# A change to a kernel

A Trainium2 kernel in raw Bass. Each change is traced through the code before it is run; then its result is given, and at the end why.

## The inputs

From the reference program:

~~~python
kernel_name = 'mk_macaron_d2_jaxref_r8_c91a48'
~~~

The reference program's inputs, by name, type and shape:

~~~text
L0_attn_x: float32 [2, 1024, 256]
L0_attn_w_qkv: float32 [6144, 256]
L0_attn_w_out: float32 [256, 2048]
L0_ffn_w_gate_up: float32 [2048, 256]
L0_ffn_w_proj: float32 [256, 1024]
L1_attn_W_Q: float32 [256, 256]
L1_attn_W_K: float32 [256, 256]
L1_attn_W_V: float32 [256, 256]
L1_ffn_gate_w: float32 [8, 256]
L1_ffn_gate_b: float32 [8]
L1_ffn_W1: float32 [8, 128, 256]
L1_ffn_W2: float32 [8, 256, 128]
L1_ffn_W3: float32 [8, 128, 256]
L1_ffn_Ws1: float32 [128, 256]
L1_ffn_Ws2: float32 [256, 128]
L1_ffn_Ws3: float32 [128, 256]
~~~

## The kernel

This version passes the check below. Parts that the changes do not touch are left out, as marked.

~~~python
import math
from collections import namedtuple
import numpy as np
import concourse.bass as bass
from concourse import mybir
from concourse.alu_op_type import AluOpType as ALU
B, S, D = 2, 1024, 256
P = 128
TT = S // P
DC = D // P
HALF = 512
NHALF = S // HALF
# ... lines 13 to 25 left out
def shape_tables():
# ... lines 27 to 40 left out
    xpos = np.stack([x.T for x in (cos * scale, sin * scale, cos * down, sin * down)], 1).astype(f).copy()
# ... lines 42 to 49 left out
class Signal:
    def __init__(self, sem, stages, per_pair, per_head, first):
        self.sem, self.stages, self.per_pair, self.per_head, self.first = sem, stages, per_pair, per_head, first
# ... lines 53 to 61 left out
    def in_pair(self, p, i):
        return self.first + p * self.per_pair + i
    def in_head(self, n, i):
        return n * self.per_head + i
def build_program(nc, x, w_qkv, w_out, w_gu, w_proj, W_Q, W_K, W_V, gate_w, gate_b, W1, W2, W3, Ws1, Ws2, Ws3,
# ... lines 67 to 229 left out
    rp_s = sb("rp_s", [P, 2, HALF], f32)
# ... lines 231 to 254 left out
    PHASES = [(b, half) for b in range(B) for half in range(NHALF)]
# ... lines 256 to 260 left out
    END_BANKS = [(4, 6, 7, 5), (4, 2, 3, 5)]
# ... lines 262 to 279 left out
        3: [Side("v", 0, 2, 7, op3)],
        4: [Side("qk", 0, 7, 6, ("qk", 0, 6)), Side(*op4, 7, ("v", 0, 2))],
        5: [Side("v", 0, 3, 7, op4)],
        6: [Side("qk", 1, 0, 6, ("qk", 0, 7)), Side(*op5, 7, ("v", 0, 3))],
        7: [],
        8: [Side("qk", 1, 1, 6, ("qk", 1, 0)), Side(*op6, 7, op5)],
        9: [],
        10: [Side("qk", 1, 2, 6, ("qk", 1, 1)), Side(*op7, 7, op6)],
        11: [],
        12: [Side("qk", 1, 3, 6, ("qk", 1, 2)), Side("op", 0, 0, 7, op7)],
        13: [Side("v", 1, 0, 7, ("op", 0, 0))],
        14: [Side("qk", 1, 4, 6, ("qk", 1, 3)), Side("op", 0, 1, 7, ("v", 1, 0))],
        15: [Side("v", 1, 1, 7, ("op", 0, 1))]}
    SIDES = {}
    SIDES["even"] = {**always,
        11: [Side("wo", 0, 0, 7, op7)],
        12: [Side("qk", 1, 3, 6, ("qk", 1, 2)), Side("op", 0, 0, 7, ("wo", 0, 0))]}
    SIDES["odd"] = {**always,
        1: [Side("w", 1, 1, 7, op2)],
        2: [Side("qk", 0, 6, 6, ("qk", 0, 5)), Side(*op3, 7, ("w", 1, 1))],
        7: [Side("w", 1, 0, 7, op5)],
        8: [Side("qk", 1, 1, 6, ("qk", 1, 0)), Side(*op6, 7, ("w", 1, 0))],
        9: [Side("w", 1, 2, 7, op6)],
        10: [Side("qk", 1, 2, 6, ("qk", 1, 1)), Side(*op7, 7, ("w", 1, 2))]}
    SIDES["first"] = {
        0: [Side("qk", 0, 4, 6, ("v", 0, 0))],
        1: [Side("v", 0, 2, 7, ("v", 0, 1))],
        2: [Side("qk", 0, 5, 6, ("qk", 0, 4))],
        3: [Side("qk", 0, 6, 7, ("v", 0, 2))],
        4: [Side("ln", 1, 0, 6, ("qk", 0, 5))],
        5: [Side("ln", 1, 1, 7, ("qk", 0, 6))],
        6: [Side("v", 0, 3, 6, ("ln", 1, 0))],
        7: [Side("ln", 1, 2, 7, ("ln", 1, 1)), Side("qk", 0, 7, 6, ("v", 0, 3))],
        8: [Side("qk", 1, 0, 7, ("ln", 1, 2))],
        9: [Side("ln", 1, 3, 6, ("qk", 0, 7))],
        10: [Side("qk", 1, 1, 6, ("ln", 1, 3)), Side("v", 1, 0, 7, ("qk", 1, 0))],
        11: [Side("wo", 0, 0, 7, ("v", 1, 0))],
        12: [Side("qk", 1, 2, 6, ("qk", 1, 1)), Side("op", 0, 0, 7, ("wo", 0, 0))],
# ... lines 318 to 323 stand in the diff
    SIDES["last"] = {**{s: [side for side in sides if side.d < 1] for s, sides in always.items()},
        11: [Side("ln", 1, 0, 7, op7)],
        12: [Side("op", 0, 0, 7, ("ln", 1, 0))],
        13: [Side("ln", 1, 1, 7, ("op", 0, 0))],
        14: [Side("op", 0, 1, 7, ("ln", 1, 1))]}
    SIDES["tail"] = {s: [] for s in range(SLOTS)}
    SIDES["tail"].update({
        0: [Side(*op2, 6, ("qk", -1, 7))], 1: [Side(*op3, 7, op1)],
        4: [Side(*op4, 6, op2)], 5: [Side(*op5, 7, op3)],
        8: [Side(*op6, 6, op4)], 9: [Side(*op7, 7, op5)]})
    TAIL = 10
    XN_TILES, XN_AHEAD = {2: (0,), 5: (3,)}, {3: (1,), 4: (2,)}
    LN_SIDE = {"first": (1, 1), "last": (0, 2), "tail": (0, 2)}
    NP = B * PAIRS
    def block_done(s, body):
        done = {11: (0, 0), 15: (1, 0), 3: (2, -1), 7: (3, -1)}.get(s)
        return done if done and (body != "first" or done[1] == 0) and (body != "tail" or done[1] < 0) else None
    def pv_part(s):
        return (s - PV_LAG, 0) if s >= PV_LAG else (s - PV_LAG + SLOTS, -1)
    def body_of(p):
        return {0: "first", 1: "second", NP - 1: "last", NP: "tail"}.get(p, "odd" if p % B else "even")
    def has_slots(body):
        return body != "tail"
    def has_before(body):
        return body != "first"
    from contextlib import ExitStack
    ctx = ExitStack()
    with ctx:
        def signal(name, per_b=0, per_pair=0, stages=1, per_head=0, first=0):
            parts = [(per_b // stages, per_b // stages)] * stages if isinstance(per_b, int) else per_b
            return Signal(ctx.enter_context(nc.semaphore(name)), parts, per_pair, per_head, first)
        two_banks = [ctx.enter_context(nc.psum_tensor(f"banks{i}", [P, 2 * HALF], f32)) for i in range(4)]
        bank = [two_banks[i // 2][:, (i % 2) * HALF:(i % 2 + 1) * HALF] for i in range(8)]
        consts_in = signal("consts_in")
        QUANT = [(0, 0, NG_GU // 2), (0, NG_GU // 2, NG_GU), (1, 0, NG_P)]
        w_in, w_abs, w_bf16, w_scaled, quant_step = (
            [signal(f"{n}{i}") for i in range(len(QUANT))] for n in ("w_in", "w_abs", "w_bf16", "w_scaled", "quant_step"))
        N_QUANT = 6
# ... lines 362 to 366 left out
        x_out = signal("x_out")
        x_added = signal("x_added", X_STAGES, SLOTS, first=B * TT)
        N_LN_STEPS = 6
        ln_stats, ln_step = signal("ln_stats", NLN * TT, stages=NLN), signal("ln_step", NLN * NHALF * N_LN_STEPS, stages=NLN)
        ln_var, ln_rstd = signal("ln_var", NLN * NHALF, stages=NLN), signal("ln_rstd", NLN * NHALF, stages=NLN)
        ln_shift = signal("ln_shift", NHALF)
        xn_ready = signal("xn_ready", NLN * TT, stages=NLN)
        xT_psum, xT_hi_done, xT_done = (signal(n, NLN * NHALF * DC, stages=NLN) for n in ("xT_psum", "xT_hi_done", "xT_done"))
        gate_ready, up_ready, silu_done, h_ready, h_hi_done, h_sq_done = (
            signal(n, per_head=NS) for n in ("gate_ready", "up_ready", "silu_done", "h_ready", "h_hi_done", "h_sq_done"))
        h_lo_pool, h_lo_done = signal("h_lo_pool"), signal("h_lo_done")
        lo_before_pool, lo_before_vector = (0, N_POOL_LO), (0, NS - N_POOL_LO)
        sq_added = signal("sq_added", per_head=len(PHASES) * (FT - 1))
        down_ready = signal("down_ready", per_head=len(PHASES) * TPH)
        sq_psum, ms_ready, inv_ready = (signal(n, per_head=len(PHASES)) for n in ("sq_psum", "ms_ready", "inv_ready"))
        moe_in = [signal(f"moe_in{i}") for i in range(2)]
        mo_wT, mo_whi, mo_wlo = signal("mo_wT"), signal("mo_whi"), signal("mo_wlo")
        lgT_psum, lgT_copied = signal("lgT_psum", 2 * NHALF, stages=2), signal("lgT_copied", 2 * NHALF, stages=2)
        mo_logits, router_step, router_exp = (signal(n, 2 * c, stages=2) for n, c in (("mo_logits", 1), ("router_step", 20), ("router_exp", 1)))
        mo_gate, mo_up, mo_silu, mo_h_ready, mo_hi_done, mo_lo_done = (
            signal(n, per_head=QUARTERS * NX) for n in ("mo_gate", "mo_up", "mo_silu", "mo_h_ready", "mo_hi_done", "mo_lo_done"))
        mo_down = signal("mo_down", per_head=2 * QUARTERS * NX)
        l_squared, l_step, l_psum, l_rooted = (signal(n) for n in ("l_squared", "l_step", "l_psum", "l_rooted"))
        ret_in, tables_in = signal("ret_in"), signal("tables_in")
        r_hi_done, r_lo_done = signal("r_hi_done"), signal("r_lo_done")
        r_even_ready, r_odd_ready, r_sine_odd, r_cosine_odd, r_sine_even, r_cosine_even, r_even, r_odd = (
            signal(n, 4) for n in ("r_even_ready", "r_odd_ready", "r_sine_odd", "r_cosine_odd", "r_sine_even", "r_cosine_even", "r_even", "r_odd"))
        r_qhi, r_qlo = signal("r_qhi", 8), signal("r_qlo", 8)
        r_v_ready, r_vhi, r_vlo = (signal(n, TT) for n in ("r_v_ready", "r_vhi", "r_vlo"))
        RS = TPH + 2 * TPH
        r_s_ready, r_decayed, r_athi, r_atlo = (signal(n, RS) for n in ("r_s_ready", "r_decayed", "r_athi", "r_atlo"))
        r_out = signal("r_out", TT)
        rope_in = signal("rope_in")
        a_in = [signal(f"a_in{m}", per_head=16) for m in range(3)]
        o_in = signal("o_in", per_head=16)
        w_all_in = [signal(f"w_all_in{m}") for m in range(3)]
        w_squared, w_norm_psum, w_norm_made, w_root_made, w_scales = (
            signal(n) for n in ("w_squared", "w_norm_psum", "w_norm_made", "w_root_made", "w_scales"))
        N_SCALES = 4
# ... lines 406 to 411 stand in the diff
        s_ready, max_done, bias_done, exp_done, ph_done = (
            signal(n, 0, SLOTS) for n in ("s_ready", "max_done", "bias_done", "exp_done", "ph_done"))
        pl_done = signal("pl_done", 0, SLOTS)
        pt_in = [signal(f"pt_in{i}", 0, 2 * 16 * BLOCKS) for i in range(4)]
        pv_done, rinv_done = signal("pv_done", 0, 4 * BLOCKS), signal("rinv_done", 0, BLOCKS)
        o_hi_done, o_lo_done = signal("o_hi_done", 0, BLOCKS), signal("o_lo_done", 0, BLOCKS)
        op_psum = signal("op_psum", 0, 8)
        SETUP_GU = [(c, r0) for r0 in range(0, 2 * FT, 4) for c in range(DC)]
        SETUP_BANK = [2, 3, 4, 5]
        GU_BY_V = (5, 7)
        N_GU = len(SETUP_GU)
        N_WP = FT // 2
        N_GU_ACT, N_GU_V = N_GU - len(GU_BY_V), len(GU_BY_V)
        SQ_FIRST, SQ_AT = 2, [(1, 0), (1, 1), (1, 2), (1, 3), (1, 4), (2, 0), (2, 1), (2, 2), (2, 3), (2, 4)]
        N_SETUP_ACT, N_SETUP_V = 1 + N_GU_ACT + N_WP // 2, N_GU_V + N_WP // 2
        N_ROUTER = 20
        LN_GROUPS = NHALF * DC
        UPS = ([(0, 0), (1, 0), (0, 1), (1, 1), (2, 0), (2, 1), (0, 2), (1, 2), (2, 2), (0, 3), (1, 3), (2, 3)]
               + [(e, c) for e in (3, 4, 5) for c in range(QUARTERS)]
               + [(e, c) for h in range(B) for e in (6, 7, 8) for c in (2 * h, 2 * h + 1)])
        up_no = {u: i for i, u in enumerate(UPS)}
        NU = len(UPS)
        DOWNS = ([(0, 0), (1, 0), (0, 1), (1, 1), (2, 0), (2, 1), (0, 2), (0, 3), (1, 2), (1, 3), (2, 2), (2, 3)] + UPS[12:])
        down_no = {d: i for i, d in enumerate(DOWNS)}
        FIRST_DOWN, TWO_DOWNS = 6, (18, 22, 26, 28)
        downs_after, at_down = [], 0
        for i in range(NU):
            count = 0 if i < FIRST_DOWN else 2 if i in TWO_DOWNS else 1
            downs_after.append(range(at_down, at_down + count))
            at_down += count
        TRAILING = range(at_down, NU)
        LATE_DOWNS = [downs_after[i][1] for i in TWO_DOWNS]
        down_bank = [6 if n in LATE_DOWNS else 2 if n == NU - 1 else 4 for n in range(NU)]
        down_before = [max([k for k in range(n) if down_bank[k] == down_bank[n]], default=None) for n in range(NU)]
        WEIGHTS_AFTER = {0: 2, 7: 3, 13: 4, 15: 5, 17: 6, 20: 7, 24: 8}
        LAST_OF_FIRST = down_no[NX - 1, 1]
        LN_AFTER = next(i for i in range(NU) if LAST_OF_FIRST in downs_after[i])
        assert LN_AFTER + 4 < NU
        assert sorted(DOWNS) == sorted(UPS)
# ... lines 451 to 459 left out
        def _(sp):
# ... lines 461 to 516 left out
            for p in range(NP):
                n = p // B
                for z in range(SLOTS):
# ... lines 520 to 526 left out
                    if p % B and z in (3, 9, 11) and n + 2 < PAIRS:
                        i = (3, 9, 11).index(z)
# ... lines 529 to 559 left out
        def _(pool):
# ... lines 561 to 565 left out
            def ffn(f, l):
# ... lines 567 to 570 left out
                def sum_squares(s):
# ... lines 572 to 576 left out
                    elif phase >= 2:
# ... lines 578 to 598 left out
                    if ht:
                        sum_squares(s)
                    if phase == 2 and ht == 4:
                        rsqrt_ln(0, l + 1, 0)
                    if (f, phase, ht) == (1, 1, 4):
                        pool.wait_ge(l_step.sem, 5)
                        nc.gpsimd.tensor_tensor(l_root[:], l_norm[:], neg_half[:, 0:3], ALU.pow).then_inc(l_rooted.sem, 1)
                if f == 0:
                    rsqrt_ln(1, l + 1, 0)
                rsqrt_rms(len(PHASES) - 1)
            def rope_sine(j, c, order=QKO):
                half = order[j % 4] % 2
                pool.wait_ge(rope_shift.sem, c(rope_shift, 2 * (j + 1)))
                nc.gpsimd.tensor_tensor(rp_b[:, j % 2, :], rp_s[:, j % 2, :], rope[:, 1, half * HALF:(half + 1) * HALF],
                                        ALU.mult).then_inc(rope_b.sem, 1)
            def rope_lo(j, c):
                r, k = j // 4, QKO[j % 4]
                cols = slice(k % 2 * HALF, (k % 2 + 1) * HALF)
                pool.wait_ge(qk_hi.sem, c(qk_hi, j + 1))
                nc.gpsimd.tensor_tensor(QK_lo[:, r, k // 2, cols], rp_q[:, j % 2, :], QK_hi[:, r, k // 2, cols],
                                        ALU.subtract).then_inc(qk_lo.sem, 1)
            def attention_pair(body, base):
                def of(sig, i, d=0):
                    return sig.in_pair(base + d, i)
                def of_head(sig, i, d=0):
                    return sig.in_head((base + d) // B, i)
                def probs_lo(z, d):
                    k = ((base + d) * SLOTS + z) % 3
                    pool.wait_ge(ph_done.sem, of(ph_done, z + 1, d))
                    nc.gpsimd.tensor_tensor(Pl[:, z % 4, :], Pm[:, k, :], Ph[:, z % 4, :], ALU.subtract).then_inc(pl_done.sem, 1)
                def sides_of(s):
                    if s >= 0:
                        return [side for side in SIDES[body][s] if side.name == "qk"]
                    if has_before(body):
                        return [side._replace(d=side.d - 1) for side in SIDES[body_of(base - 1)][s + SLOTS] if side.name == "qk"]
                    return []
                for s in range(SLOTS if has_slots(body) else 1):
                    if has_slots(body):
# ... lines 637 to 649 stand in the diff
                            rope_lo(3, of)
                        for side in sides_of(s - 3) if body != "first" or s < SLOTS - 1 else []:
                            rope_lo(side.i, lambda sig, i, d=side.d: of(sig, i, d))
                    if body == "last" and s == 8:
                        rsqrt_ln(0, 2, 0)
            def attention():
                pool.wait_ge(rope_in.sem, 16)
                def pre(sig, i):
                    return sig.in_pair(0, i)
                for j in range(4):
                    if j >= 2:
                        pool.wait_ge(rope_sum.sem, pre(rope_sum, j - 1))
                    if j == 3:
                        rsqrt_ln(1, 1, 1)
                    rope_sine(j, pre, PRE_QKO)
                attention_pair("first", 0)
                attention_pair("second", 1)
                for p in range(2, NP - 1):
                    attention_pair("odd" if p % B else "even", p)
                attention_pair("last", NP - 1)
                attention_pair("tail", NP)
            def experts(m, l):
                rsqrt_ln(1, l, 0)
                rsqrt_ln(1, l, 1)
                for i, (e, c) in enumerate(UPS):
                    slot = (m * NX + e) % LAG
                    pool.wait_ge(mo_hi_done.sem, mo_hi_done.in_head(m, i + 1))
                    nc.gpsimd.tensor_tensor(mT_lo[:, slot, c, :], mo_h[:, i % 2, :], mT_hi[:, slot, c, :],
                                            ALU.subtract).then_inc(mo_lo_done.sem, 1)
                    if m == 0 and i == LN_AFTER:
                        rsqrt_ln(0, l + 1, 0)
                        rsqrt_ln(0, l + 1, 1)
            def rotation(b, groups):
                for g in groups:
                    m, half = RET_QK[g]
                    cols = slice(half * HALF, (half + 1) * HALF)
                    pool.wait_ge(r_cosine_even.sem, r_cosine_even.at(b, g + 1))
                    nc.gpsimd.tensor_tensor(rot[:, g % 2, 0, :], rot[:, g % 2, 0, :], rot[:, g % 2, 1, :], ALU.subtract).then_inc(r_even.sem, 1)
                    for n, (which, chunk) in enumerate(((2, 1), (0, 0))):
# ... lines 689 to 715 left out
        def _(act):
            copy = ACT.Copy
# ... lines 718 to 720 left out
            def bf16_of(i):
                nc.scalar.activation(of_part(q_w, i), of_part(raw, i), copy).then_inc(w_bf16[i].sem, 1)
            def scaled(i):
                act.wait_ge(quant_step[i].sem, 2)
                to, scale = of_part(q_scaled, i), of_part(q_scale, i)
                nc.scalar.activation(to, scale.unsqueeze(2).broadcast_to([P, scale.shape[1], GROUP]), copy).then_inc(w_scaled[i].sem, 1)
# ... lines 727 to 732 left out
            nc.scalar.activation(identb[:], ident[:], copy).then_inc(identb_made.sem, 1)
            scaled(1)
            def ln_hi_part(b, l, half, c, src):
                act.wait_ge(xT_psum.sem, xT_psum.at(b, l * LN_GROUPS + half * DC + c + 1))
                nc.scalar.activation(x16[:, b, c, half, 0, :], src, copy).then_inc(xT_hi_done.sem, 1)
# ... lines 738 to 741 left out
            nc.scalar.activation(gwT[:].rearrange("p c e -> p (c e)"), bank[0][:, 0:DC * NE], copy).then_inc(setup_copied.sem, 1)
# ... lines 743 to 747 left out
            for i, (c, r0) in enumerate(SETUP_GU):
# ... lines 749 to 759 left out
                nc.scalar.activation(WguT[:, c, r0 * P:(r0 + 4) * P], bank[SETUP_BANK[i % 4]],
                                     copy).then_inc(setup_copied.sem, 1)
            def down_weights(i):
                act.wait_ge(setup_T.sem, 1 + N_GU + i + 1)
                nc.scalar.activation(WpT[:, 2 * i:2 * i + 2, :].rearrange("p a d -> p (a d)"), bank[4 + i], copy).then_inc(setup_copied.sem, 1)
            def ffn(f, l):
# ... lines 766 to 770 left out
                def hi(s):
                    act.wait_ge(h_ready.sem, h_ready.in_head(f, s + 1))
                    nc.scalar.activation(hT_hi[:, s // FT % NHALF, s % FT, :], ff_h[:, s % 3, :], copy).then_inc(h_hi_done.sem, 1)
                def square(s):
                    phase, ht = s // FT, s % FT
                    if ht > 2:
                        act.wait_ge(sq_added.sem, sq_added.in_head(f, phase * (FT - 1) + ht - 2))
                    elif ht and phase:
                        act.wait_ge(sq_added.sem, sq_added.in_head(f, phase * (FT - 1)))
                    to = ff_sq[:, s % 2, :] if ht else sq_sum[:, phase % NHALF, 0, :]
                    nc.scalar.activation(to, ff_h[:, s % 3, :], ACT.Square).then_inc(h_sq_done.sem, 1)
                for s in range(NS):
                    phase, ht = s // FT, s % FT
                    if (f, s) == (0, 6):
                        down_weights(1)
                        down_weights(3)
                    if (f, s) == (0, 4):
                        ln_hi(0, l, 1)
                    silu(s)
                    if (f, s) == (0, 0):
                        scaled(2)
                    if s:
                        hi(s - 1)
                        square(s - 1)
                    if f and s == 5:
                        ln_hi(0, l, 1)
                    if f == 0 and (phase, ht) in SQ_AT:
                        weights_squared(SQ_FIRST + SQ_AT.index((phase, ht)))
                    if phase in (1, 2) and ht == 6:
                        ln_hi(1, l, phase - 1)
                    if phase == 3 and ht in (3, 7):
                        ln_hi(0, l + 1, ht // 4)
                hi(NS - 1)
                square(NS - 1)
                if f == 0:
                    for i in range(3):
                        weights_hi(W_ORDER[i], bank[i], w_psum.in_head(0, i + 1))
                else:
                    expert_weights_hi(0)
                    expert_weights_hi(1)
            def weights_hi(m, src, ready):
                act.wait_ge(w_psum.sem, ready)
                act.wait_ge(w_scales.sem, N_SCALES)
                nc.scalar.activation(aT_hi[:, m].rearrange("p c o -> p (c o)"), src, copy,
                                     scale=w_inv[:, m:m + 1]).then_inc(w_hi_done.sem, 1)
# ... lines 816 to 823 stand in the diff
                r, k = j // 4, order[j % 4]
                act.wait_ge(rope_sum.sem, summed)
                nc.scalar.activation(QK_hi[:, r, k // 2, k % 2 * HALF:(k % 2 + 1) * HALF], rp_q[:, j % 2, :],
                                     copy).then_inc(qk_hi.sem, 1)
            def attention_pair(body, base):
                def of(sig, i, d=0):
                    return sig.in_pair(base + d, i)
                def of_head(sig, i, d=0):
                    return sig.in_head((base + d) // B, i)
                def exponentials(z):
                    act.wait_ge(bias_done.sem, of(bias_done, z + 1))
                    k = (base * SLOTS + z) % 3
                    if z >= 3:
                        act.wait_ge(pl_done.sem, of(pl_done, z - 2))
                    elif has_before(body):
                        act.wait_ge(pl_done.sem, of(pl_done, z - 2 + SLOTS, -1))
                    nc.scalar.activation(Pm[:, k, :], two_banks[z % 2][:], ACT.Exp, bias=nbias[:, z:z + 1],
                                         scale=s_scale[:], accum_out=rsum[:, z:z + 1]).then_inc(exp_done.sem, 1)
                def probs_hi(z):
                    act.wait_ge(exp_done.sem, of(exp_done, z + 1))
                    if z >= 4:
                        act.wait_ge(pt_in[z % 4].sem, of(pt_in[z % 4], 32 * (z // 4)))
                    elif has_before(body):
                        act.wait_ge(pt_in[z % 4].sem, of(pt_in[z % 4], 32 * BLOCKS, -1))
                    nc.scalar.activation(Ph[:, z % 4, :], Pm[:, (base * SLOTS + z) % 3, :], copy).then_inc(ph_done.sem, 1)
                def out_hi(w, d):
                    act.wait_ge(pv_done.sem, of(pv_done, 4 * w + 4, d))
                    if w:
                        act.wait_ge(op_psum.sem, of(op_psum, 2 * w, d))
                    elif has_before(body):
                        act.wait_ge(op_psum.sem, of(op_psum, 8, d - 1))
                    nc.scalar.activation(O_hi[:], bank[4 + w % 2], copy).then_inc(o_hi_done.sem, 1)
                def norm_squares(k):
                    act.wait_ge(moe_in[k % 2].sem, 48 * (k // 2 + 1))
                    raw = moe_raw[:, k % 2]
                    if k < NX:
                        nc.scalar.activation(raw[:, 0:2, :], raw[:, 0:2, :], ACT.Square, accum_out=l_sq[:, 0, k:k + 1]).then_inc(l_squared.sem, 1)
                        nc.scalar.activation(raw[:, 2, :], raw[:, 2, :], ACT.Square, accum_out=l_sq[:, 1, k:k + 1]).then_inc(l_squared.sem, 1)
                    else:
                        nc.scalar.activation(raw, raw, ACT.Square, accum_out=l_sq_r[:, k - NX:k - NX + 1]).then_inc(l_squared.sem, 1)
                def side_work(side):
# ... lines 865 to 871 stand in the diff
                        values_hi((base + side.d) % 2, side.i, src, of(v_psum, side.i + 1, side.d))
                    elif side.name == "ln":
                        of_x, l = LN_SIDE[body]
                        ln_hi_part(of_x, l, side.i // DC, side.i % DC, src)
                    elif side.name == "wo":
                        act.wait_ge(wo_psum.sem, of_head(wo_psum, 1))
                        nc.scalar.activation(oT_hi[:].rearrange("p r d -> p (r d)"), src, copy,
                                             scale=w_back[:, 2:3]).then_inc(wo_hi_done.sem, 1)
                def sides_of(s):
                    if s >= 0:
                        return [side for side in SIDES[body][s] if side.name == "qk"]
                    if has_before(body):
                        return [side._replace(d=side.d - 1) for side in SIDES[body_of(base - 1)][s + SLOTS] if side.name == "qk"]
                    return []
                for s in range(SLOTS if has_slots(body) else TAIL):
                    if block_done(s, body):
                        out_hi(*block_done(s, body))
                    if has_slots(body):
                        exponentials(s)
                    if body == "first" and s == 1:
                        rope_hi(3, of(rope_sum, 4))
                    for side in SIDES[body][s]:
                        side_work(side)
                    if has_slots(body):
                        for side in sides_of(s - 2):
                            rope_hi(side.i, of(rope_sum, side.i + 1, side.d))
                        probs_hi(s)
                    if body == "even" and s in (7, 9) and base - 2 + (s - 7) // 2 < N_NORM_LOADS:
                        norm_squares(base - 2 + (s - 7) // 2)
            def attention():
                def pre(sig, i):
                    return sig.in_pair(0, i)
                nc.scalar.activation(rinv[:, 0:1], ident[:, 0:1], ACT.Exp)
                rope_shift_step(0, bank[3], pre(qk_psum, 1))
                rope_shift_step(1, bank[0], pre(qk_psum, 2))
                act.wait_ge(rope_b.sem, pre(rope_b, 1))
                rope_shift_step(2, bank[4], pre(qk_psum, 3))
                rope_hi(0, pre(rope_sum, 1), PRE_QKO)
# ... lines 910 to 914 left out
                rope_shift_step(3, bank[5], pre(qk_psum, 4))
                attention_pair("first", 0)
# ... lines 917 to 921 left out
            def expert_weights_hi(q):
# ... lines 923 to 925 left out
                nc.scalar.activation(w13_hi[q % LAG][:].rearrange("p a c i -> p (a c i)"), bank[6], copy,
                                     scale=l_inv[:, 0:1]).then_inc(mo_whi.sem, 1)
                act.wait_ge(mo_wT.sem, 2 * q + 2)
                nc.scalar.activation(w2_hi[q % LAG][:], bank[7][:, 0:D], copy, scale=l_inv[:, 1:2]).then_inc(mo_whi.sem, 1)
            def experts(m, l):
                q0 = m * NX
                def silu_hi(i):
# ... lines 933 to 938 left out
                    nc.scalar.activation(mT_hi[:, (q0 + e) % LAG, c, :], mo_h[:, i % 2, :], copy).then_inc(mo_hi_done.sem, 1)
                def logits_copy(b):
                    if b:
                        act.wait_ge(mo_logits.sem, mo_logits.at(b - 1, m + 1))
                    for half in range(NHALF):
                        act.wait_ge(lgT_psum.sem, lgT_psum.at(b, m * NHALF + half + 1))
                        nc.scalar.activation(lgT[:, half * HALF:(half + 1) * HALF], bank[4 + 2 * b + half][0:NE, :], copy,
# ... lines 946 to 949 left out
                for i in range(NU):
# ... lines 951 to 963 left out
                    if m == 0 and i in (14, 19, 22):
                        retention_weights_hi((14, 19, 22).index(i))
                if m == 0:
                    ln_hi(0, l + 1, 1)
            def retention_weights_hi(part):
                act.wait_ge(ret_in.sem, 16 * 3)
                if part == 2:
                    nc.scalar.activation(r_hi[:, part], r_raw[:, part], copy, scale=l_inv[:, 2:3]).then_inc(r_hi_done.sem, 1)
                    return
                raw = r_raw[:, part].rearrange("p c (i two) -> p c i two", two=2)
                for odd in range(2):
                    nc.scalar.activation(r_hi[:, part, :, odd * P:(odd + 1) * P], raw[:, :, :, odd], copy,
                                         scale=l_inv[:, 2:3]).then_inc(r_hi_done.sem, 1)
            def rotation(b, groups):
                for g in groups:
                    m, half = RET_QK[g]
                    for n, (which, chunk, sig) in enumerate(((2, 1, r_odd), (0, 0, r_even))):
                        act.wait_ge(sig.sem, sig.at(b, g + 1))
                        nc.scalar.activation(rq_hi[:, m, chunk, half * HALF:(half + 1) * HALF], rot[:, g % 2, which, :],
                                             copy).then_inc(r_qhi.sem, 1)
            def retention(b, l):
                def v_hi(t):
                    act.wait_ge(r_v_ready.sem, r_v_ready.at(b, t + 1))
                    nc.scalar.activation(rv_hi[:, t, :], bank[4 + t % 4][:, 0:D], copy).then_inc(r_vhi.sem, 1)
# ... lines 988 to 1004 left out
                for i, (nh, mt, c0) in enumerate(RET_STEPS):
# ... lines 1006 to 1012 left out
                    nc.scalar.activation(at_hi[:, mt, c0:], ra_[:, i % 4, c0:], copy).then_inc(r_athi.sem, 1)
# ... lines 1014 to 1028 left out
        def _(dve):
# ... lines 1030 to 1059 left out
            def ln_lo_part(b, l, half, c, src):
                dve.wait_ge(xT_hi_done.sem, xT_hi_done.at(b, l * LN_GROUPS + half * DC + c + 1))
                nc.vector.tensor_tensor(x16[:, b, c, half, 1, :], src, x16[:, b, c, half, 0, :], ALU.subtract).then_inc(xT_done.sem, 1)
# ... lines 1063 to 1170 left out
            def ffn(f, l):
# ... lines 1172 to 1189 left out
                def add(phase, j):
                    b, half = PHASES[phase]
                    t = half * TPH + j
                    src = bank[END_BANKS[f][j] if phase == len(PHASES) - 1 else 4 + j % 2]
                    dve.wait_ge(inv_ready.sem, inv_ready.in_head(f, phase + 1))
                    dve.wait_ge(down_ready.sem, down_ready.in_head(f, phase * TPH + j + 1))
                    nc.vector.scalar_tensor_tensor(X[:, b, t, :], src[:, 0:D], inv05[:, t:t + 1], X[:, b, t, :],
                                                   ALU.mult, ALU.add).then_inc(x_added.sem, 1)
                    ln_statistics(b, l + 1, t)
                for s in range(NS):
# ... lines 1200 to 1214 left out
                    if phase:
# ... lines 1216 to 1221 left out
                        if ht in (4, 5, 7):
                            add(phase - 1, (4, 5, 7).index(ht))
# ... lines 1224 to 1278 left out
                    add(len(PHASES) - 1, j)
                    if f and j == 1:
                        expert_weights_lo(1)
                    if f == 0 and j == 1:
                        ln_normalise(1, l + 1, 0)
            def weights_lo(m, src, ready):
                dve.wait_ge(w_hi_done.sem, ready)
                nc.vector.scalar_tensor_tensor(aT_lo[:, m].rearrange("p c o -> p (c o)"), src, w_inv[:, m:m + 1],
                                               aT_hi[:, m].rearrange("p c o -> p (c o)"), ALU.mult,
                                               ALU.subtract).then_inc(w_lo_done.sem, 1)
            def values_lo(k, i, src, ready):
                dve.wait_ge(v_hi_done.sem, ready)
                to, of = (x[:, k, 2 * i:2 * i + 2, :].rearrange("p t o -> p (t o)") for x in (V_lo, V_hi))
                nc.vector.tensor_tensor(to, src, of, ALU.subtract).then_inc(v_lo_done.sem, 1)
            def rope_cos(j, src, shifted, order=QKO):
                half = order[j % 4] % 2
                dve.wait_ge(rope_shift.sem, shifted)
                nc.vector.tensor_tensor(src, src, rope[:, 0, half * HALF:(half + 1) * HALF], ALU.mult).then_inc(rope_cos_done.sem, 1)
            def rope_add(j, src, c):
                dve.wait_ge(rope_cos_done.sem, c(rope_cos_done, j + 1))
                dve.wait_ge(rope_b.sem, c(rope_b, j + 1))
                nc.vector.tensor_tensor(rp_q[:, j % 2, :], src, rp_b[:, j % 2, :], ALU.add).then_inc(rope_sum.sem, 1)
            def attention_pair(body, base):
                def of(sig, i, d=0):
                    return sig.in_pair(base + d, i)
                def of_head(sig, i, d=0):
                    return sig.in_head((base + d) // B, i)
                def maximum(z):
                    dve.wait_ge(s_ready.sem, of(s_ready, z + 1))
                    nc.vector.tensor_reduce(nmax[:, z:z + 1], two_banks[z % 2][:], AX, ALU.max, negate=True).then_inc(max_done.sem, 1)
                    dve.wait_ge(max_done.sem, of(max_done, z + 1))
                    nc.vector.tensor_scalar(nbias[:, z:z + 1], nmax[:, z:z + 1], s_scale[:], P_EXP * math.log(2.0),
                                            ALU.mult, ALU.add).then_inc(bias_done.sem, 1)
                def sum_inverse(w, d):
                    dve.wait_ge(exp_done.sem, of(exp_done, 4 * w + 4, d))
                    nc.vector.reciprocal(rinv[:, 4 * w:4 * w + 4], rsum[:, 4 * w:4 * w + 4]).then_inc(rinv_done.sem, 1)
                def out_lo(w, d):
                    dve.wait_ge(o_hi_done.sem, of(o_hi_done, w + 1, d))
                    nc.vector.tensor_tensor(O_lo[:], bank[4 + w % 2], fl(O_hi[:]), ALU.subtract).then_inc(o_lo_done.sem, 1)
# ... lines 1318 to 1323 stand in the diff
                    elif side.name == "w":
                        weights_lo(side.i, src, of_head(w_hi_done, W_ORDER.index(side.i) + 1, side.d))
                    elif side.name == "v":
                        values_lo((base + side.d) % 2, side.i, src, of(v_hi_done, side.i + 1, side.d))
                    elif side.name == "ln":
                        of_x, l = LN_SIDE[body]
                        ln_lo_part(of_x, l, side.i // DC, side.i % DC, src)
                    elif side.name == "wo":
                        dve.wait_ge(wo_hi_done.sem, of_head(wo_hi_done, 1))
                        nc.vector.scalar_tensor_tensor(oT_lo[:].rearrange("p r d -> p (r d)"), src, w_back[:, 2:3],
                                                       fl(oT_hi[:].rearrange("p r d -> p (r d)")), ALU.mult,
                                                       ALU.subtract).then_inc(wo_lo_done.sem, 1)
                def add_head(side):
                    dve.wait_ge(op_psum.sem, of(op_psum, side.i + 1, side.d))
                    dve.wait_ge(rinv_done.sem, of(rinv_done, side.i // 2 + 1, side.d))
                    for j in range(2):
                        q = 2 * side.i + j
                        t = q % TT
                        of_x = (base + side.d) % B
                        nc.vector.scalar_tensor_tensor(X[:, of_x, t, :], bank[side.bank][:, j * D:(j + 1) * D], rinv[:, q:q + 1],
                                                       X[:, of_x, t, :], ALU.mult, ALU.add).then_inc(x_added.sem, 1)
                        if body in ("last", "tail") and side.d < 0 and q >= TT:
                            ln_statistics(of_x, 2, t)
                for s in range(SLOTS if has_slots(body) else TAIL):
                    if body == "first" and s in AHEAD:
                        second_part(AHEAD[s])
                    if has_slots(body):
                        maximum(s)
                    if body == "first" and s == 0:
                        values_lo(0, 1, bank[7], of(v_hi_done, 2))
                    if body == "first" and s == 1:
                        rope_cos(3, bank[5], of(rope_shift, 8), PRE_QKO)
                        rope_add(3, bank[5], of)
                    if body == "tail" and block_done(s, body):
                        out_lo(*block_done(s, body))
                    if body == "first" and s in XN_AHEAD:
                        ln_normalise(1, 1, 1, XN_AHEAD[s])
                    for side in SIDES[body][s - 1] if s else SIDES[body_of(base - 1)][SLOTS - 1] if has_before(body) else []:
                        if body == "first" and s in AHEAD and side == AHEAD[s]:
# ... lines 1363 to 1366 left out
                    if body == "first" and s in XN_TILES:
                        ln_normalise(1, 1, 1, XN_TILES[s])
                    if s % 4 == 1:
                        if s == 1 and has_before(body):
# ... lines 1371 to 1380 left out
            def attention():
# ... lines 1382 to 1389 left out
                rope_cos(0, bank[3], pre(rope_shift, 2), PRE_QKO)
                rope_add(0, bank[3], pre)
                rope_cos(1, bank[0], pre(rope_shift, 4), PRE_QKO)
                rope_add(1, bank[0], pre)
                rope_cos(2, bank[4], pre(rope_shift, 6), PRE_QKO)
# ... lines 1395 to 1401 left out
                attention_pair("first", 0)
# ... lines 1403 to 1454 left out
            def experts(m, l):
# ... lines 1456 to 1462 left out
                def add(n):
                    e, c = DOWNS[n]
                    b, half = c // NHALF, c % NHALF
                    for i in range(2):
                        dve.wait_ge(mo_down.sem, mo_down.in_head(m, 2 * n + i + 1))
                        src = bank[down_bank[n] + i]
                        for j in range(2):
                            t = half * TPH + 2 * i + j
                            weight = dw05[:, b, t, e:e + 1] if e < NE else mo_back05[:]
                            nc.vector.scalar_tensor_tensor(X[:, b, t, :], src[:, j * D:(j + 1) * D], weight, X[:, b, t, :],
# ... lines 1473 to 1478 left out
                for i in range(NU):
# ... lines 1480 to 1506 left out
                    if m == 0 and i in (14, 19, 22):
                        retention_weights_lo((14, 19, 22).index(i))
# ... lines 1509 to 1525 left out
            def rotation(b, groups):
                for g in groups:
# ... lines 1528 to 1536 left out
                    elif b:
# ... lines 1538 to 1547 left out
            def retention(b, l):
# ... lines 1549 to 1551 left out
                def decayed(i):
# ... lines 1553 to 1556 left out
                    elif b:
# ... lines 1558 to 1615 left out
        def _(pe):
            nc.disable_value_cache = False
            def split3(to, hi, lo, rhs_hi, rhs_lo, first, last):
                nc.tensor.matmul(to, hi, rhs_hi, start=first, stop=False)
# ... lines 1620 to 1769 left out
            def project(b, j, to, order=QKO):
# ... lines 1771 to 1775 left out
                last.then_inc(qk_psum.sem, 1)
# ... lines 1777 to 1783 left out
            def attention_pair(body, base):
                def of(sig, i, d=0):
                    return sig.in_pair(base + d, i)
                def of_head(sig, i, d=0):
                    return sig.in_head((base + d) // B, i)
                def scores_of(z):
# ... lines 1790 to 1794 left out
                    elif has_before(body):
                        pe.wait_ge(exp_done.sem, of(exp_done, z - 1 + SLOTS, -1))
                    for half in range(NHALF):
                        if body == "first" and z < 2 and half == 0:
# ... lines 1799 to 1803 left out
                def times_v(part, d):
                    w, quarter = part // 4, part % 4
                    hw = slice(w // 2 * HD, (w // 2 + 1) * HD)
                    if quarter == 0:
                        if w >= 2:
                            pe.wait_ge(o_lo_done.sem, of(o_lo_done, w - 1, d))
                        elif has_before(body):
# ... lines 1811 to 1819 left out
                def bank_free(after):
# ... lines 1821 to 1823 left out
                    elif name == "qk":
                        pe.wait_ge(rope_sum.sem, of(rope_sum, i + 1, d))
                    elif name == "v":
                        pe.wait_ge(v_lo_done.sem, of(v_lo_done, i + 1, d))
                    elif name == "w":
                        pe.wait_ge(w_lo_done.sem, of_head(w_lo_done, W_ORDER.index(i) + 1, d))
                    elif name == "ln":
# ... lines 1831 to 1834 left out
                def side_work(side):
                    to, d, i = bank[side.bank], side.d, side.i
                    bank_free(side.after)
                    if side.name == "qk":
                        pe.wait_ge(w_lo_done.sem, of_head(w_lo_done, W_ORDER.index(QKO[i % 4] // 2) + 1, d))
                        if body == "first" and d:
                            x_ready(1, 1, QKO[i % 4] % 2)
                        project((base + d) % B, i, to)
                    elif side.name == "v":
                        pe.wait_ge(w_lo_done.sem, of_head(w_lo_done, 3, d))
                        values((base + d) % B, i, to)
                    elif side.name == "w":
                        pe.wait_ge(a_in[i].sem, of_head(a_in[i], 16, d))
                        weights(i, to)
                    elif side.name == "ln":
                        of_x, l = LN_SIDE[body]
                        transpose_part(of_x, l, i // DC, i % DC, to)
                    elif side.name == "wo":
# ... lines 1853 to 1867 left out
                for s in range(SLOTS if has_slots(body) else TAIL):
# ... lines 1869 to 1871 left out
                    if has_before(body) if d else has_slots(body):
# ... lines 1873 to 1875 left out
            def attention():
# ... lines 1877 to 1895 left out
                attention_pair("first", 0)
# ... lines 1897 to 2001 left out
            def rotation(b, groups):
                for g in groups:
# ... lines 2004 to 2012 left out
                    elif b:
# ... lines 2014 to 2020 left out
            def retention(b, l):
                def values_of(t):
                    if t >= 4:
                        pe.wait_ge(r_vlo.sem, r_vlo.at(b, t - 3))
                    elif b:
# ... lines 2026 to 2046 left out
                def mix(t):
# ... lines 2048 to 2050 left out
                    elif t < TPH + 2:
                        pe.wait_ge(x_added.sem, x_added.at(b, RET_X + t - 3))
                    elif t == TPH + 2 and b < B - 1:
# ... lines 2054 to 2115 left out
~~~

## The check

Each version is built for the chip and then run in the instruction-level simulator with its race detector on. The run must end, and the outputs must be finite and agree with the reference within bounds. A version can fail by a data race, a semaphore race, a deadlock, NaN or inf, wrong values, a read of memory that it has not written, or a refusal by the build. The simulator fills memory that was never written with NaN and refuses most reads of bytes that still belong to an earlier tile.

## Change 1, to the kernel above

~~~diff
--- before.py
+++ after.py
@@ -318,6 +318,7 @@
         13: [Side("v", 1, 1, 7, ("op", 0, 0))],
         14: [Side("qk", 1, 3, 6, ("qk", 1, 2)), Side("op", 0, 1, 7, ("v", 1, 1))],
         15: [Side("qk", 1, 4, 7, ("op", 0, 1))]}
+    HALF_SHIFTED = (5, 6)
     AHEAD = {8: SIDES["first"][7][0], 10: SIDES["first"][9][0], 11: SIDES["first"][10][1]}
     SIDES["second"] = {**SIDES["odd"],
         0: [Side("qk", 0, 5, 6, ("qk", 0, 3)), Side(*op2, 7, ("qk", 0, 4))]}
@@ -406,6 +407,7 @@
         w_psum, w_hi_done, w_lo_done = (signal(n, per_head=3) for n in ("w_psum", "w_hi_done", "w_lo_done"))
         wo_psum, wo_hi_done, wo_lo_done = (signal(n, per_head=1) for n in ("wo_psum", "wo_hi_done", "wo_lo_done"))
         rope_shift = signal("rope_shift", 0, 2 * 8)
+        half_shifted = signal("half_shifted", len(HALF_SHIFTED))
         qk_psum, rope_cos_done, rope_b, rope_sum, qk_hi, qk_lo = (
             signal(n, 0, 8) for n in ("qk_psum", "rope_cos_done", "rope_b", "rope_sum", "qk_hi", "qk_lo"))
         v_psum, v_hi_done, v_lo_done = (signal(n, 0, 4) for n in ("v_psum", "v_hi_done", "v_lo_done"))
@@ -637,13 +639,17 @@
                         for side in sides_of(s - 1):
                             c = (lambda sig, i, d=side.d: of(sig, i, d))
                             pool.wait_ge(rope_sum.sem, c(rope_sum, side.i - 1))
+                            if body == "first" and not side.d and side.i in HALF_SHIFTED:
+                                pool.wait_ge(half_shifted.sem, HALF_SHIFTED.index(side.i) + 1)
                             rope_sine(side.i, c)
                     if body == "first" and s == SLOTS - 1:
                         for side in sides_of(s - 3):
                             rope_lo(side.i, lambda sig, i, d=side.d: of(sig, i, d))
-                    if s:
+                    if body == "first" and s == 4:
+                        probs_lo(2, 0)
+                    if s and (body != "first" or s != 3):
                         probs_lo(s - 1, 0)
-                    elif has_before(body):
+                    elif not s and has_before(body):
                         probs_lo(SLOTS - 1, -1)
                     if has_slots(body):
                         if s == 1 and body == "first":
@@ -816,8 +822,11 @@
             def values_hi(k, i, src, ready):
                 act.wait_ge(v_psum.sem, ready)
                 nc.scalar.activation(V_hi[:, k, 2 * i:2 * i + 2, :].rearrange("p t o -> p (t o)"), src, copy).then_inc(v_hi_done.sem, 1)
-            def rope_shift_step(j, src, ready):
+            def rope_shift_step(j, src, ready, both=True):
                 act.wait_ge(qk_psum.sem, ready)
+                if not both:
+                    nc.scalar.activation(rp_s[0:64, j % 2, :], src[64:128, :], copy).then_inc(rope_shift.sem, 2)
+                    return
                 nc.scalar.activation(rp_s[0:64, j % 2, :], src[64:128, :], copy).then_inc(rope_shift.sem, 1)
                 nc.scalar.activation(rp_s[64:128, j % 2, :], src[0:64, :], copy).then_inc(rope_shift.sem, 1)
             def rope_hi(j, summed, order=QKO):
@@ -865,7 +874,8 @@
                     src = bank[side.bank]
                     if side.name == "qk":
                         act.wait_ge(rope_b.sem, of(rope_b, side.i - 1, side.d))
-                        rope_shift_step(side.i, src, of(qk_psum, side.i + 1, side.d))
+                        rope_shift_step(side.i, src, of(qk_psum, side.i + 1, side.d),
+                                        both=body != "first" or side.d or side.i not in HALF_SHIFTED)
                     elif side.name == "w":
                         weights_hi(side.i, src, of_head(w_psum, W_ORDER.index(side.i) + 1, side.d))
                     elif side.name == "v":
@@ -1318,6 +1328,10 @@
                 def second_part(side):
                     src = bank[side.bank]
                     if side.name == "qk":
+                        if body == "first" and not side.d and side.i in HALF_SHIFTED:
+                            dve.wait_ge(rope_shift.sem, of(rope_shift, 2 * (side.i + 1)))
+                            nc.vector.tensor_copy(rp_s[64:128, side.i % 2, :], src[0:64, :]).then_inc(half_shifted.sem, 1)
+                            dve.wait_ge(half_shifted.sem, HALF_SHIFTED.index(side.i) + 1)
                         rope_cos(side.i, src, of(rope_shift, 2 * (side.i + 1), side.d))
                         dve.wait_ge(qk_lo.sem, of(qk_lo, side.i - 1, side.d))
                         rope_add(side.i, src, lambda sig, i: of(sig, i, side.d))
~~~

### Trace

1. The hunks in order.
 - `HALF_SHIFTED = (5, 6)`: a build-time tuple.
 - Signal `half_shifted`: one new semaphore, two increments.
 - Pool: a wait on `half_shifted` before `rope_sine` for qk 5 and 6 in "first"; `probs_lo(2, 0)` moves from slot 3 to slot 4.
 - ACT: `rope_shift_step` gains `both`. With False it writes only `rp_s[0:64]` and increments `rope_shift` by 2.
 - ACT `side_work`: passes `both`, False only for "first", d = 0, i in (5, 6).
 - DVE `second_part`: copies `src[0:64]` to `rp_s[64:128]`, increments `half_shifted`, waits for it, then does `rope_cos`.

2. Which trips use the new path? In SIDES["first"], qk 5 with d=0 is in slot 2 (bank 6) and qk 6 in slot 3 (bank 7). The d=1 qk entries in "first" run only from 0 to 4. "second" has `Side("qk", 0, 5, 6, ...)`, but body differs, so ACT uses both=True and neither Pool nor DVE takes the branch. All three engines test the same condition. DVE runs `second_part` at s for SIDES[s-1]: qk 5 at s=3, qk 6 at s=4. AHEAD has keys 8, 10 and 11, so it displaces neither.

3. Does `rope_shift` keep its totals? qk 5: the earlier five steps give 10, and the single activation takes it to 12 = 2*(5+1). qk 6 gives 14. qk 7 then adds 1+1 to 16. All increments are on ACT's FIFO queue. Nothing waits for 11 or 13. The total of 16 per pair is intact.

4. Is an increment of 2 legal on a compute instruction? The Trainium skill's overview lists compute semaphores as stepping by 1, and every compute increment printed in the passing code is 1. No printed line shows the builder refusing a larger amount, and the DMA page speaks of completion increments above the usual one only for DMA. This is a residual risk of a refusal, not a demonstrated one.

5. Who writes rp_s before Pool reads it for j=5? Slot 5 % 2 = 1. ACT writes partitions 0:64 (`rope_shift` 12), DVE writes 64:128 (`half_shifted` 1). Pool waits `rope_sum` 4, `half_shifted` 1, and in `rope_sine` `rope_shift` 12. Both halves are covered. For j=6, slot 0: `half_shifted` 2 and `rope_shift` 14. DVE issues the two copies in order and waits after each, so values 1 and 2 each have one meaning. No other increment exists.

6. Could the DVE copy overwrite data Pool still reads? Slot 1 was last read for j=3. ACT waits `rope_b` at side.i - 1 = 4, which is j=3 finished, before its activation; DVE waits `rope_shift` 12, produced by that activation. The order Pool, ACT, DVE is carried by semaphores. ACT's older write of `rp_s[64:128, 1]` for j=3 counted toward 8. j=6 goes the same way with `rope_b` 5, which is j=4 finished.

7. Could a later ACT write overtake Pool or the DVE copy? qk 7 at slot 7 waits `rope_b` 6, after Pool's j=5 multiply, which waited `half_shifted` 1. qk (d=1, i=0) at slot 8 waits `rope_b` 8-1=7, after j=6. Both overwrites are ordered through Pool.

8. PSUM. ACT reads `src[64:128]` of bank 6; DVE's copy reads `src[0:64]` after `rope_shift` 12, so the two engines never overlap in the bank. PE's write is ordered by ACT's wait on `qk_psum` 6. `rope_cos` overwrites `src` only after `half_shifted` 1, so the copy has read its input. PE reuses the bank only after `rope_sum` i+1, later on the same DVE chain. VectorE may read PSUM and write SBUF, the copy has one input, and a 64-partition shift from 0 to 64 matches the shift ACT performs. `bank` and `rp_s` are both f32, so the values stay the same.

9. Does the new Pool wait close a cycle? Pool at s=3 waits `half_shifted` 1. DVE at s=3 does `maximum(3)` and `ln_normalise` tile 1, then the copy. `maximum(3)` needs scores 3, whose printed pattern of release is an earlier exponential; exp 2 carries no `pl_done` wait in "first". The copy needs ACT slot 2's shift: `rope_b` 4, from the preamble. Pool then does `rope_sine(5)`, and DVE's `rope_add` gets `rope_b` 6. Its `qk_lo` 4 comes from `rope_lo(3)`, at Pool s=1. Nothing comes back to Pool s=3.

10. Pool at s=4 waits `rope_sum` 5 (j=4, DVE s=1) and `half_shifted` 2. DVE first finishes qk 5, at s=3, then `maximum(4)` at s=4, needing scores 4, with exp 2 or exp 3. The copy needs ACT slot 3: `rope_b` 5 from Pool s=1. PE's qk 6 needs v 2's `v_lo`, DVE s=2. DVE's later `qk_lo` 5 is `rope_lo(4)` at Pool s=3, sent before this wait. No cycle.

11. The moved `probs_lo`. In "first": s=1 does 0, s=2 does 1, s=3 skips, s=4 does 2 then 3, s=5 does 4, s=15 does 14, and "second" s=0 does 15. Each z appears once and in order. Other bodies keep `if s`, and `elif not s and has_before(body)` equals the old branch; "tail" runs s=0 only.

12. Who waits for the late third `pl_done`? `exponentials(5)` waits `pl_done` 3. That is ACT slot 5, while Pool s=4 needs ACT only through slot 3. Exp 4 needs `pl_done` 2, given at s=2. Pm slot 2 is therefore not overwritten before Pool reads it, and `Ph[2]` is rewritten only at z=6 under `pt_in[2]` 32. `Pl[2]` is next written at z=6, after `ph_done` 7, which carries that same wait. SP's loop is partly left out, but `probs_hi(4)` needs only the z=0 transposes. `block_done` puts block 0 at s=11, so P·V for z=2 comes well after s=4.

13. `ln_normalise` at s=3 and s=4 has unprinted waits. PE's ln transposes start in slot 4 and need tile 3, normalised by DVE at s=5, so DVE at s=4 cannot be waiting on them. The rstd comes from Pool's preamble before j=3.

14. Forecast: no race or cycle follows from the printed lines. The riskiest new access is DVE's write of `rp_s[64:128]` against Pool, closed by Pool's `half_shifted` wait before it and by `rope_b` through ACT after it. What remains is the increment of 2 and one more semaphore. The change should pass.

Verdict before the run: it passes the check (chance of passing: 86 in 100).

### Result

The version passed the check.

## Why change 1 passed

A near version failed with a semaphore race:

~~~text
SemaphoreRace: DVE (I-7628) waits for semaphore $209 rope_shift >= 12, which can be met by DVE (I-7626) (incremented it to 12) and also by Activation (I-3535) (incremented it to 13): on hardware the wait may pass after either.
~~~

From that version to this one:

~~~diff
--- before.py
+++ after.py
@@ -408,4 +408,5 @@
         wo_psum, wo_hi_done, wo_lo_done = (signal(n, per_head=1) for n in ("wo_psum", "wo_hi_done", "wo_lo_done"))
         rope_shift = signal("rope_shift", 0, 2 * 8)
+        half_shifted = signal("half_shifted", len(HALF_SHIFTED))
         qk_psum, rope_cos_done, rope_b, rope_sum, qk_hi, qk_lo = (
             signal(n, 0, 8) for n in ("qk_psum", "rope_cos_done", "rope_b", "rope_sum", "qk_hi", "qk_lo"))
@@ -639,4 +640,6 @@
                             c = (lambda sig, i, d=side.d: of(sig, i, d))
                             pool.wait_ge(rope_sum.sem, c(rope_sum, side.i - 1))
+                            if body == "first" and not side.d and side.i in HALF_SHIFTED:
+                                pool.wait_ge(half_shifted.sem, HALF_SHIFTED.index(side.i) + 1)
                             rope_sine(side.i, c)
                     if body == "first" and s == SLOTS - 1:
@@ -822,7 +825,8 @@
             def rope_shift_step(j, src, ready, both=True):
                 act.wait_ge(qk_psum.sem, ready)
+                if not both:
+                    nc.scalar.activation(rp_s[0:64, j % 2, :], src[64:128, :], copy).then_inc(rope_shift.sem, 2)
+                    return
                 nc.scalar.activation(rp_s[0:64, j % 2, :], src[64:128, :], copy).then_inc(rope_shift.sem, 1)
-                if not both:
-                    return
                 nc.scalar.activation(rp_s[64:128, j % 2, :], src[0:64, :], copy).then_inc(rope_shift.sem, 1)
             def rope_hi(j, summed, order=QKO):
@@ -1326,6 +1330,7 @@
                     if side.name == "qk":
                         if body == "first" and not side.d and side.i in HALF_SHIFTED:
-                            dve.wait_ge(rope_shift.sem, of(rope_shift, 2 * side.i + 1))
-                            nc.vector.tensor_copy(rp_s[64:128, side.i % 2, :], src[0:64, :]).then_inc(rope_shift.sem, 1)
+                            dve.wait_ge(rope_shift.sem, of(rope_shift, 2 * (side.i + 1)))
+                            nc.vector.tensor_copy(rp_s[64:128, side.i % 2, :], src[0:64, :]).then_inc(half_shifted.sem, 1)
+                            dve.wait_ge(half_shifted.sem, HALF_SHIFTED.index(side.i) + 1)
                         rope_cos(side.i, src, of(rope_shift, 2 * (side.i + 1), side.d))
                         dve.wait_ge(qk_lo.sem, of(qk_lo, side.i - 1, side.d))
~~~

The easiest place to break is the split of one shift between two engines. For qk 5 and 6 of "first", ACT writes `rp_s[0:64]` and DVE writes `rp_s[64:128]`.

In the near version both incremented `rope_shift`. ACT took it to 11 and the DVE copy to 12, and `rope_cos` waited for 12. ACT's shift for qk 6 waits only for `qk_psum` 7 and `rope_b` 5, and neither depends on the DVE copy for qk 5. Its increment could therefore stand in for DVE's. The message names this: the wait for 12 can be met by DVE I-7626 or by Activation I-3535.

Here ACT alone increments `rope_shift`. `.then_inc(rope_shift.sem, 2)` takes it from 10 to 12, then to 14, on a strict FIFO queue. DVE alone increments `half_shifted`, to 1 and then 2. DVE waits on it before `rope_cos` overwrites `src`, and Pool waits on it before `rope_sine` reads `rp_s`. The next overwrites of each slot wait for `rope_b` 6 and 7, which follow those Pool reads.

The deciding rule comes from the message: an increment that a wait does not count, but that can meet the wait in place of one that it counts, must be ordered after that wait or after the increments that it counts.

On a chip. No chip run of this version is shown, and a pass in the simulator leaves that open.

The trace in hindsight. The forecast was right. Steps 3 and 5 decided it: `rope_shift` is raised by ACT alone, and `half_shifted` by DVE alone. Steps 6 and 7 close the reuse of both `rp_s` slots.

Step 13 is false at "need tile 3"; that the ln transposes start in slot 4 is true. The ln sides 0 and 1 in slots 4 and 5 have half `side.i // DC` = 0, while the tiles in `XN_TILES` and `XN_AHEAD` go to `ln_normalise(1, 1, 1, ...)`, which is half 1. The first ln side of half 1 is i = 2, in slot 7. The conclusion that DVE at s=4 waits on no such transpose survives.

The pass settles step 4's doubt for the build: an increment of 2 on an activation is accepted. Steps 9, 12 and 13 leaned partly on left-out lines.

To carry over. When part of a step moves to another engine, check whether both engines now increment one semaphore and whether the first engine's next increment can meet a wait meant for the second's. Here a separate semaphore, waited on by both the reader and the overwriter, removes that ambiguity.
